# A change to a kernel

A Trainium2 kernel in raw Bass. Each change is traced through the code before it is run; then its result is given, and at the end why.

## The inputs

From the reference program:

~~~python
kernel_name = 'mk_macaron_d1_jaxref_r8_966a44'
_drawn_inputs = setup_inputs
def setup_inputs(seed: int=0):
    np.random.seed(seed)
    _w = jnp.asarray
    def _L0_attn_setup():
        import jax, jax.numpy as jnp
        import numpy as np
        HIDDEN = 256
        KEY_DIM = 256
        NUM_HEADS = 16
        EPS = 1e-05
        def rms_norm(x, w, eps=EPS):
            ms = jnp.mean(x * x, axis=-1, keepdims=True)
            return x * jax.lax.rsqrt(ms + eps) * w
        key = jax.random.key(seed)
        ks = jax.random.split(key, 6)
        bound = 1.0 / np.sqrt(HIDDEN)
        x = jax.random.normal(ks[0], (2, 256, HIDDEN), dtype=jnp.float32)
        rms_w = jnp.ones((HIDDEN,), dtype=jnp.float32)
        Wq = jax.random.uniform(ks[1], (HIDDEN, KEY_DIM), jnp.float32, -bound, bound)
        Wk = jax.random.uniform(ks[2], (HIDDEN, KEY_DIM), jnp.float32, -bound, bound)
        Wv = jax.random.uniform(ks[3], (HIDDEN, KEY_DIM), jnp.float32, -bound, bound)
        Wo = jax.random.uniform(ks[4], (KEY_DIM, HIDDEN), jnp.float32, -bound, bound)
        return {'x': x, 'rms_w': rms_w, 'Wq': Wq, 'Wk': Wk, 'Wv': Wv, 'Wo': Wo}
    _L0_attn_in = _L0_attn_setup()
    def _L0_ffn_setup():
        import jax, jax.numpy as jnp
        import numpy as np
        B, S, D, FF, E = (4, 256, 256, 1024, 2)
        key = jax.random.key(seed)
        k0, k1, k2, k3, k4 = jax.random.split(key, 5)
        s = 0.02
        return {'hidden_states': jax.random.normal(k0, (B, S, D), jnp.float32), 'gate_w': jax.random.normal(k1, (E, D), jnp.float32) * s, 'w_gate': jax.random.normal(k2, (E, FF, D), jnp.float32) * s, 'w_up': jax.random.normal(k3, (E, FF, D), jnp.float32) * s, 'w_down': jax.random.normal(k4, (E, D, FF), jnp.float32) * s}
    _L0_ffn_in = _L0_ffn_setup()
    _d = {'L0_attn_x': _L0_attn_in['x'], 'L0_attn_rms_w': _L0_attn_in['rms_w'], 'L0_attn_Wq': _L0_attn_in['Wq'], 'L0_attn_Wk': _L0_attn_in['Wk'], 'L0_attn_Wv': _L0_attn_in['Wv'], 'L0_attn_Wo': _L0_attn_in['Wo'], 'L0_ffn_gate_w': _L0_ffn_in['gate_w'], 'L0_ffn_w_gate': _L0_ffn_in['w_gate'], 'L0_ffn_w_up': _L0_ffn_in['w_up'], 'L0_ffn_w_down': _L0_ffn_in['w_down']}
    _x0 = _d['L0_attn_x']
    _d['L0_attn_x'] = jax.random.normal(jax.random.fold_in(jax.random.key(seed), 1), (8, 512, 256), dtype=_x0.dtype)
    del _x0
    return _d
def setup_inputs(seed=0):
    import zlib
    import numpy as np
    out = dict(_drawn_inputs(seed))
    spreads = {'L0_attn_rms_w': (1.0, 0.6)}
    factors = {'L0_attn_Wq': 8.0,
     'L0_attn_Wk': 8.0,
     'L0_attn_Wv': 2.836,
     'L0_attn_Wo': 2.777,
     'L0_ffn_gate_w': 5.196,
     'L0_ffn_w_gate': 3.817,
     'L0_ffn_w_up': 3.774,
     'L0_ffn_w_down': 3.773}
    for name, (base, spread) in spreads.items():
        noise = np.random.default_rng([zlib.crc32(name.encode()), seed]).standard_normal(out[name].shape)
        drawn = base * np.exp(spread * noise) if base else spread * noise
        out[name] = jnp.asarray(drawn.astype(out[name].dtype))
    for name, factor in factors.items():
        out[name] = (out[name] * factor).astype(out[name].dtype)
    return out
~~~

## The kernel

This version passes the check below. Parts that the changes do not touch are left out, as marked.

~~~python
from contextlib import ExitStack
import concourse.bass as bass
from concourse import mybir
F32 = mybir.dt.float32
F32R = mybir.dt.float32r
BF16 = mybir.dt.bfloat16
F16 = mybir.dt.float16
I32 = mybir.dt.int32
ALU = mybir.AluOpType
ACT = mybir.ActivationFunctionType
AX = mybir.AxisListType
P = 128
B, S, D = 8, 512, 256
E, FF = 2, 1024
H = 16
HD = D // H
T = S // P
KB = D // P
FB = FF // P
EPS = 1e-5
HUGE = 3e38
QPART = [0, 1, 0, 1]
KPART = [0, 0, 1, 1]
ROWS = HD * len(QPART)
MAX_ROWS = 3
MAX_AT_ROW = ROWS + 1
VW = 2 * HD + 1
HALVES = 2
HH = H // HALVES
GROUPS = 4
HG = H // GROUPS
PAIRS = HG // 2
ATTN_EXP = 5
MAX_SCALE = 2.0**15
TWO_SCALES = 2.0**113 * (1 + 0x7800 / 2**23)
WQ, WK, WV, WO = 0, D, 2 * D, 3 * D
QF = FB // 2
WE = 2 * 2 * KB * FF
DE = 2 * FB * D
XSCALE = 2.0**11
H_SCALE = 2.0**-54
PASSES = [[("first", 0)], [("first", 1)], [("first", 2), ("first", 3)], [("first", 4), ("first", 5)], [("second", 0)],
          [("second", 1)], [("first", 6)], [("first", 7), ("second", 2)], [("second", 3), ("second", 4)],
          [("second", 5)], [("second", 6)], [("second", 7)]]
ITEMS = [(n, i, what, b) for n, batches in enumerate(PASSES) for i, (what, b) in enumerate(batches)]
ITEM_OF = {(what, b): k for k, (n, i, what, b) in enumerate(ITEMS)}
SLOTS = [T * len(batches) + 1 for batches in PASSES]
ITEM_AT, SLOT_AT = [0], [0]
# ... lines 49 to 51 left out
UNITS = [(n, s, q) for n, slots in enumerate(SLOTS) for s in range(slots) for q in range(2)]
MAX_SLOTS = max(SLOTS)
PLACES = MAX_SLOTS * P
MAX_COUNT = 2**10
XBUFS = 6
ROUTES = 4
ONES_UNIT = 8
SPARE = [u for u, (n, s, q) in enumerate(UNITS)
         if q == 1 and n in (0, 1, len(PASSES) - 1) and (n, s) != (1, SLOTS[1] - 1)]
LAST_EARLY = max(u for u in SPARE if UNITS[u][0] < 2)
FIRST_LATE = min(u for u in SPARE if UNITS[u][0] >= 2)
S_FILLS = [[(0, 3, 0)], [(1, 3, 0)], [(0, 2, 0), (0, 0, 384)], [(1, 2, 0), (1, 0, 384)], [(0, 1, 0), (1, 1, 256)]]
ST_FILLS = [[(0, 0, 0)], [(1, 0, 0)], [(0, 1, 0), (0, 3, 384)], [(1, 1, 0), (1, 3, 384)], [(0, 2, 0), (1, 2, 256)]]
KINDS = len(S_FILLS)
FILLS = KINDS * PAIRS
PARTS = B * GROUPS
PROJ = [("q", 0), ("k", 0), ("v", 0), ("v", 1), ("q", 1), ("k", 1)]
NP = len(PROJ)
GU_PIECES, DOWN_PIECES = 8, 4
PIECES = GU_PIECES + DOWN_PIECES + KB
UNIT_POINTS = 6
SLOT_POINTS = 2 * UNIT_POINTS
PASS_AT = [SLOT_POINTS * at for at in SLOT_AT[:4]] + [336, 396, 462, 522, 630, 738, 798, 865]
PART_AT = 115
PART_POINTS = 21
FILL_POINTS = PART_POINTS / 10
LEAD = 33
PAIR_LAG = 9
NORM_AT = [-40, -39.5, -38.5, -36, -34, -32.4]
RESIDUAL_AT = -33
PROJ_AT = [-30.7, -28.2, -25.7, -23.2, -20.7, -18.2]
STORE_LAG = 1.0
QK_IN_AT = [-22, -16, -14, -14]
MAX_PARTS_AT = 21.5
ROW_MAX_AT = 24
SOFTMAX_AT = 31
PV_LAG = 3
OUT_AT = [122, 123.5, 125.5, 127.5]
ROUTE_STEPS = [("l_stats", 0, 0.0), ("l_stats", 1, 0.5), ("l_rstd", 0, 1.5), ("l_norm", 0, 4.0),
               ("l_split", 0, 6.0), ("l_dlogit", 0, 6.5), ("l_exp", 0, 10.5), ("l_prefix", 0, 11.0),
               ("l_pos", 0, 11.2), ("l_coef", 0, 13.0), ("l_scatter", 0, 14.5), ("l_load", 0, 19.0)]
START_AT = {("l_stats", 0): -60, ("l_stats", 1): -59.9, ("l_rstd", 0): -59.8, ("l_norm", 0): -59.7,
            ("l_split", 0): -59.6, ("l_dlogit", 0): -56.5, ("l_exp", 0): -56.4, ("l_prefix", 0): -55.9,
            ("l_pos", 0): -55.8, ("l_coef", 0): 20, ("l_scatter", 0): -55, ("l_load", 0): -54}
MAX_AT = [-59, -58, -57, -56, -55, -54, -53, -52, -51.2, -51, -46.8, -46.6]
SCALE_AT = [-50.5, 3.9, 23]
SPLIT_AT = [-50, -49, -48, -47, -46, 1.2, 2.2, 4, 5, 7, 13, 15, 26, 28]
def part_at(p, point):
    return PART_AT + PART_POINTS * p + point
def master():
    plan = []
    def put(at, *stage):
        plan.append((at, len(plan), stage))
    for u, (n, s, q) in enumerate(UNITS):
        p = PASS_AT[n] + SLOT_POINTS * s + UNIT_POINTS * q
        if s == 0 and q == 1:
            put(p, "flags", n)
        for kb in range(KB):
            put(p + kb, "gate", u, kb)
            put(p + 2 + kb, "up", u, kb)
            put(p + 10 + kb, "down", u, kb)
        put(p + 5.5, "h_split", u)
        if q:
            put(p + 11.3, "y_out", u // 2)
            put(p + 12.3, "y_store", u // 2)
    for k, (n, i, what, b) in enumerate(ITEMS):
        end = PASS_AT[n] + SLOT_POINTS * SLOTS[n] + 5.2 * i
        put(end + 8, "y_gather", k)
        put(end + 13, "x_update", k)
        at = PASS_AT[n] - LEAD - PAIR_LAG * (len(PASSES[n]) - 1 - i)
        if what == "second":
            at = max(at, part_at(GROUPS * b, OUT_AT[3] + 1))
        elif b >= 2:
            put(at - 8, "x_load", b)
        for stage, part, off in ROUTE_STEPS:
            if stage == "l_load":
                if i == len(PASSES[n]) - 1:
                    put(START_AT[stage, part] if n == 0 else at + off, stage, n)
            else:
                put(START_AT[stage, part] if n == 0 else at + off, stage, k, part)
    for w, at in enumerate(MAX_AT):
        put(at, "w_max", w)
    for k, at in enumerate(SCALE_AT):
# ... lines 135 to 138 left out
    for b in range(B):
        first = GROUPS * b
        norm = [("stats", b, 0), ("stats", b, 1), ("rstd", b), ("norm", b), ("transpose", b, "attn", 0),
                ("transpose", b, "attn", 1)]
        for where, stage in zip(NORM_AT, norm):
            put(part_at(first, where), *stage)
        put(part_at(first, RESIDUAL_AT), "residual", b)
        for m in range(NP):
            put(part_at(first, PROJ_AT[m]), "proj", b, m)
            put(part_at(first, PROJ_AT[m] + STORE_LAG), "qk_store", b, m)
        out = [("transpose", b, "o", 0), ("transpose", b, "o", 1), ("out_proj", b, 0), ("out_proj", b, 1)]
        for where, stage in zip(OUT_AT, out):
            put(part_at(first, where), *stage)
    for p in range(PARTS):
        put(part_at(p, QK_IN_AT[p % GROUPS]), "qk_in", p)
        for f in range(FILLS):
            put(part_at(p, f * FILL_POINTS), "scores", p, f)
            at = part_at(p, SOFTMAX_AT + (f + 0.5) * FILL_POINTS)
            put(at, "scores_t", p, f)
            put(at, "exp", p, f)
            put(at + FILL_POINTS, "p_lo", p, f)
            put(at + PV_LAG * FILL_POINTS - 0.2, "pv", p, f)
            if f % KINDS == KINDS - 1:
                put(at + PV_LAG * FILL_POINTS + 0.8, "o_norm", p, f // KINDS)
        put(part_at(p, MAX_PARTS_AT), "max_parts", p)
        put(part_at(p, ROW_MAX_AT), "row_max", p)
    return [stage for _, _, stage in sorted(plan)]
class Links:
    def __init__(self, eng, sem):
        self.eng, self.sem, self.n = eng, sem, 0
    def __call__(self, ins):
        self.n += 1
        ins.then_inc(self.sem, 1)
        self.eng.wait_ge(self.sem, self.n)
def macaron(nc, x, rms_w, gate_w, w_gate, w_up, w_down, w_attn, out):
    with ExitStack() as ctx:
        def sb(name, shape, dt):
            return ctx.enter_context(nc.sbuf_tensor(name, shape, dt))
        def bank(name):
            return ctx.enter_context(nc.psum_tensor(name, [P, S], F32))
        def sem(name):
            return ctx.enter_context(nc.semaphore(name))
        def sems(name, n):
            return [sem(f"{name}{i}") for i in range(n)]
        w16 = sb("w16", [P, E * WE], F16)
        wd16 = sb("wd16", [P, E * DE], F16)
        wa_hi = sb("wa_hi", [P, KB, 4 * D], F32R)
        wa_lo = sb("wa_lo", [P, KB, 4 * D], F32R)
        x_buf = [sb(f"x_buf{n}", [P, T, D], F32) for n in range(XBUFS)]
        o_buf = sb("o_buf", [P, T, D], F32)
        xn_f = sb("xn_f", [P, T, D], F32)
        xs = sb("xs", [P, T, 2, D], F16)
        x_t = [sb(f"x_t{n}", [P, 2 * KB * PLACES], F16) for n in range(2)]
        ys = [sb(f"ys{n}", [P, D], F32) for n in range(2)]
        yt = sb("yt", [P, T, D], F32)
        xt_hi = sb("xt_hi", [P, KB, S], F32R)
        xt_lo = sb("xt_lo", [P, KB, S], F32R)
        hid = sb("hid", [P, 2, S], F32)
        h_hi = sb("h_hi", [P, 2, S], F16)
        h_lo = sb("h_lo", [P, 2, S], BF16)
        qt = sb("qt", [P, H, S], F16)
        kt = sb("kt", [P, H, S], F16)
        v_parts = [sb(f"v_parts{n}", [P, T, H, VW], F16) for n in range(2)]
        area = sb("area", [P, 11 * S], F32)
        xn = area[:, 0:T * D].rearrange("p (i d) -> p i d", i=T)
        qk_parts = area[:, 2 * S:4 * S].bitcast(F16).rearrange("p (c r n) -> p c r n", c=2, r=2)
        p_f32 = area[:, 4 * S:7 * S].rearrange("p (r n) -> p r n", r=3)
        p_f16 = area[:, 7 * S:11 * S].bitcast(F16).rearrange("p (k r n) -> p k r n", k=2, r=4)
        p_hi, p_lo = p_f16[:, 0], p_f16[:, 1]
        ident = sb("ident", [P, P], F32)
# ... lines 209 to 213 left out
        w_diff = sb("w_diff", [P, D], F32)
        rms_col = sb("rms_col", [P, KB], F32)
        minus_half = sb("minus_half", [P, T], F32)
        junk = sb("junk", [P, D], BF16)
# ... lines 218 to 224 left out
        row_min = sb("row_min", [P, 2, HG, T], F32)
# ... lines 226 to 248 left out
        w_max1 = sb("w_max1", [P, 3], F32)
        wa_max = sb("wa_max", [P, KB], F32)
        rms_abs = sb("rms_abs", [P, KB], F32)
        w_top = sb("w_top", [1, 1], F32)
        w_exp = sb("w_exp", [1, 2], I32)
# ... lines 254 to 263 left out
        qk_scratch = nc.dram_tensor("qk_scratch", [2 * HALVES, 2, HH, HD, S], F16, kind="Internal").ap()
        max_scratch = nc.dram_tensor("max_scratch", [GROUPS, MAX_ROWS * HG * T, P], F16, kind="Internal").ap()
        x_sorted = [nc.dram_tensor(f"x_sorted{n}", [PLACES, 2 * D], F16, kind="Internal").ap() for n in range(2)]
        y_sorted = [nc.dram_tensor(f"y_sorted{n}", [PLACES, D], F32, kind="Internal").ap() for n in range(2)]
        w_in = sems("w_in", PIECES)
        small_in, x_in, x_out = sem("small_in"), sems("x_in", B), sems("x_out", B)
        max_saved, max_in = sem("max_saved"), sem("max_in")
        qk_saved, qk_loaded = sems("qk_saved", HALVES), sems("qk_loaded", GROUPS)
        zeroed, scattered, xt_loaded = sems("zeroed", 2), sem("scattered"), sem("xt_loaded")
        y_saved, gathered = sems("y_saved", 2), sem("gathered")
        const_ready, ones_ready, diff_ready = sem("const_ready"), sem("ones_ready"), sem("diff_ready")
        zero_ready, v_ones_ready = sem("zero_ready"), sem("v_ones_ready")
        w_sum_done, w_max_done, w_top_done, w_two_done, w_scale_done = (
            sem("w_sum_done"), sem("w_max_done"), sem("w_top_done"), sem("w_two_done"), sem("w_scale_done"))
        w_two_out = sem("w_two_out")
        w_hi_done, w_ready = sem("w_hi_done"), sem("w_ready")
        l_stats, l_rstd, l_xn, l_hi, l_lo = sem("l_stats"), sem("l_rstd"), sem("l_xn"), sem("l_hi"), sem("l_lo")
        l_dlogit, l_exp, l_prefix, l_pos = sem("l_dlogit"), sem("l_exp"), sem("l_prefix"), sem("l_pos")
        stats_done, rstd_done, res_scale_done = sem("stats_done"), sem("rstd_done"), sem("res_scale_done")
# ... lines 283 to 286 left out
        h_hi_done, h_lo_done = sem("h_hi_done"), sem("h_lo_done")
        down_done, y_copied, x_updated = sem("down_done"), sem("y_copied"), sem("x_updated")
        proj_done, part1_done, part2_done = sem("proj_done"), sem("part1_done"), sem("part2_done")
        s_done, max_done, max_parts_done, mt_done, max_rows_done = (
# ... lines 291 to 296 left out
        def flat(ap):
            return ap.rearrange("p a b -> p (a b)")
        def w_at(kind, part, kb, f):
            return ((kind * 2 + part) * KB + kb) * FF + f
        def wd_at(part, f):
            return (part * FB + f) * D
# ... lines 303 to 323 left out
        halves = (range(T // 2), range(T // 2, T))
        def x_of(b):
            return x_buf[b % XBUFS]
        sets = {st[1:3]: n for n, st in enumerate([st for st in order if st[0] == "transpose" and st[3] == 0])}
        free, last = {}, None
        for st in order:
# ... lines 330 to 337 left out
        def lo_of(f):
            if f % KINDS == KINDS - 1:
                return lo_pool_done, f // KINDS + 1
            return lo_done, f - f // KINDS + 1
        def y_stores(n, parity):
            return 16 * ((SLOT_AT[n + 1] + 1 - parity) // 2)
        def gate_bank(u):
            return ps_s if u in SPARE else ps_g
        def up_bank(u):
            return ps_st if u in SPARE else ps_u
        def bank_user(u):
            same = [v for v in range(max(u - 2, 0), u) if (v in SPARE) == (u in SPARE)]
            return same[-1] if same else None
        def x_t_of(n):
            return x_t[n % 2][:, 0:2 * KB * P * SLOTS[n]].rearrange("p (c t) -> p c t", c=2 * KB)
        block = ctx.enter_context(nc.Block())
        @block.sync
        def _(sp):
            def batch_view(ap, b):
                return ap[b].rearrange("(i p) d -> p i d", p=P)
            sp.dma_start(x_of(0)[:], batch_view(x, 0)).then_inc(x_in[0], 16)
            sp.dma_start(o_buf[:, 0:E, :], gate_w.partition_broadcast(P)).then_inc(small_in, 16)
            sp.dma_start(rms_col[:], rms_w).then_inc(small_in, 16)
            def zero(n, blocks):
                for i in blocks:
                    sp.dma_start(x_sorted[n][i * P:(i + 1) * P, :], yt[:, 0, :].bitcast(F16)).then_inc(zeroed[n], 16)
            for w in range(PIECES):
                sp.dma_start(stage[w], raw[w]).then_inc(w_in[w], 16)
                if w == GU_PIECES // 2 - 1:
                    sp.wait_ge(zero_ready, 1)
                    zero(0, range(SLOTS[0]))
                elif w == GU_PIECES + DOWN_PIECES - 1:
                    sp.dma_start(x_of(1)[:], batch_view(x, 1)).then_inc(x_in[1], 16)
            for st in order:
                what = st[0]
                if what == "x_load":
                    b = st[1]
                    if b >= XBUFS:
                        sp.wait_ge(x_out[b - XBUFS], 16)
                    elif b >= 3:
                        sp.wait_ge(w_ready, PIECES)
                    sp.dma_start(x_of(b)[:], batch_view(x, b)).then_inc(x_in[b], 16)
                elif what == "l_load":
                    n = st[1]
                    sp.wait_ge(scattered, 64 * ITEM_AT[n + 1])
                    if n >= 2:
                        sp.wait_ge(u_done, 2 * SLOT_AT[n - 1])
                    sp.dma_start_transpose(x_t_of(n), x_sorted[n % 2][0:P * SLOTS[n], :]).then_inc(xt_loaded, 16)
                    if n == 0:
                        zero(1, range(MAX_SLOTS))
                        zero(0, range(SLOTS[0], MAX_SLOTS))
                elif what == "x_update" and ITEMS[st[1]][2] == "second":
                    k = st[1]
                    b = ITEMS[k][3]
                    sp.wait_ge(x_updated, k + 1)
                    sp.dma_start(batch_view(out, b), x_of(b)[:]).then_inc(x_out[b], 16)
                elif what == "qk_store" and PROJ[st[2]][0] != "v":
                    b, m = st[1:]
                    kind, g = PROJ[m]
                    c = "qk".index(kind)
                    sp.wait_ge(part2_done, NP * b + m + 1)
                    sp.dma_start(qk_scratch[2 * g + c].rearrange("r h d t -> (h d) r t"),
                                 qk_parts[:, c]).then_inc(qk_saved[g], 16)
                elif what == "qk_in":
                    p = st[1]
                    b, r = p // GROUPS, p % GROUPS
                    g = r * HALVES // GROUPS
                    sp.wait_ge(qk_saved[g], 32 * (b + 1))
                    if b == 0:
                        sp.wait_ge(ones_ready, 1)
                    else:
                        sp.wait_ge(st_done, FILLS * (p - GROUPS + 1))
                    to = slice(HG * r, HG * r + HG)
                    of = slice(HG * r - HH * g, HG * r - HH * g + HG)
                    for n in range(len(QPART)):
                        rows = slice(HD * n, HD * n + HD)
                        sp.dma_start(qt[rows, to, :], qk_scratch[2 * g, QPART[n], of].rearrange(
                            "h d t -> d h t")).then_inc(qk_loaded[r], 16)
                        sp.dma_start(kt[rows, to, :], qk_scratch[2 * g + 1, KPART[n], of].rearrange(
                            "h d t -> d h t")).then_inc(qk_loaded[r], 16)
                elif what == "row_max":
                    p = st[1]
                    g = p % GROUPS
                    heads = slice(HG * g, HG * g + HG)
                    sp.wait_ge(max_rows_done, p + 1)
                    sp.dma_start(max_scratch[g], max_rows[:]).then_inc(max_saved, 16)
                    sp.wait_ge(max_saved, 16 * (p + 1))
                    sp.dma_start(qt[MAX_AT_ROW:MAX_AT_ROW + MAX_ROWS, heads].rearrange("r h t -> r (h t)"),
                                 max_scratch[g].rearrange("(r n) s -> r (n s)", r=MAX_ROWS)).then_inc(max_in, 16)
            for b in range(B):
                sp.wait_ge(x_out[b], 16)
        @block.gpsimd
        def _(pool):
            link = Links(pool, pool_link)
            pool.memset(yt[:, 0, :], 0.0).then_inc(zero_ready, 1)
            link(pool.memset(ident[:], 0.0))
            link(pool.affine_select(out=ident[:], in_=ident[:], compare_op=ALU.not_equal, fill=1.0,
                                    base=0, pattern=[[-1, P]], channel_multiplier=1))
            link(pool.memset(ones[:], 1.0))
            link(pool.affine_select(out=upper[:], in_=ones[:], compare_op=ALU.is_ge, fill=0.0,
                                    base=-1, pattern=[[1, P]], channel_multiplier=-1))
            for n in range(2):
                link(pool.iota(from_top_i[:], pattern=[[-P, T]], base=P * (T * (n + 1) + 1) - 1, channel_multiplier=-1))
                link(pool.tensor_copy(from_top[n][:], from_top_i[:]))
# ... lines 442 to 452 left out
            for st in order:
# ... lines 454 to 468 left out
                elif what == "l_scatter":
# ... lines 470 to 473 left out
                    if p == 0:
                        pool.wait_ge(zeroed[0], 16 * SLOTS[0])
                    elif p < 3:
                        pool.wait_ge(zeroed[p % 2], 16 * MAX_SLOTS)
                    if p >= 2:
                        pool.wait_ge(xt_loaded, 16 * (p - 1))
                    for i in range(T):
                        pool.indirect_dma_start(
                            x_sorted[p % 2], bass.IndirectOffsetOnAxis(ap=place[n % ROUTES][:, i:i + 1], axis=0),
                            xs[:, i].rearrange("p a d -> p (a d)"), None).then_inc(scattered, 16)
                elif what == "y_gather":
                    n = st[1]
                    p = ITEMS[n][0]
                    for parity in range(2):
                        pool.wait_ge(y_saved[parity], y_stores(p, parity))
                    if n:
                        pool.wait_ge(x_updated, n)
                    else:
                        for parity in range(2):
                            pool.wait_ge(zeroed[parity], 16 * MAX_SLOTS)
                    for i in range(T):
                        pool.indirect_dma_start(
                            yt[:, i, :], None, y_sorted[p % 2][0:P * SLOTS[p], :],
                            bass.IndirectOffsetOnAxis(ap=place[n % ROUTES][:, i:i + 1], axis=0)
                        ).then_inc(gathered, 16)
                elif what == "rstd":
                    b = st[1]
                    pool.wait_ge(stats_done, b + 1)
                    mean, var = mean_var[:, :, 0], mean_var[:, :, 1]
                    pool.tensor_scalar(tmp_pool[:, 1, :], var, 1.0 + EPS, EPS * EPS, ALU.mult, ALU.add)
                    pool.tensor_scalar(tmp_pool[:, 0, :], var, EPS, None, ALU.add)
                    link(pool.tensor_scalar(minus_mean[:], mean, -1.0, None, ALU.mult))
                    link(pool.tensor_tensor(scales[:, 1], tmp_pool[:, 1], minus_half[:], ALU.pow))
                    pool.tensor_tensor(shifts[:, 1], scales[:, 1], minus_mean[:], ALU.mult).then_inc(rstd_done, 1)
                    link(pool.tensor_tensor(scales[:, 0], tmp_pool[:, 0], minus_half[:], ALU.pow))
                    pool.tensor_tensor(shifts[:, 0], scales[:, 0], minus_mean[:], ALU.mult)
                    pool.tensor_scalar(res_scale[:], scales[:, 0], 1.0, None,
                                       ALU.add).then_inc(res_scale_done, 1)
                elif what == "ones":
# ... lines 513 to 517 left out
                elif what == "h_split":
                    u = st[1]
                    pool.wait_ge(h_hi_done, u + 1)
                    for c in (slice(0, S // 2), slice(S // 2, S)):
                        pool.tensor_tensor(h_lo[:, u % 2, c], hid[:, u % 2, c], h_hi[:, u % 2, c],
                                           ALU.subtract).then_inc(h_lo_done, 1)
                elif what == "p_lo" and st[2] % KINDS == KINDS - 1:
# ... lines 525 to 529 left out
        def _(act):
            for st in order:
# ... lines 532 to 551 left out
                elif what == "l_norm":
                    n = st[1]
                    act.wait_ge(l_rstd, n + 1)
                    if n:
                        act.wait_ge(l_lo, n)
                        act.wait_ge(l_dlogit, n)
                    src = x_of(ITEMS[n][3])
                    for i in range(T):
                        ins = act.activation(xn_f[:, i, :], src[:, i, :], ACT.Identity,
# ... lines 561 to 563 left out
                    n = st[1]
                    act.wait_ge(l_xn, n + 1)
                    if n:
                        act.wait_ge(scattered, 64 * n)
                    act.activation(xs[:, :, 0, :], xn_f[:], ACT.Copy).then_inc(l_hi, 1)
                elif what == "l_exp":
                    n = st[1]
                    act.wait_ge(l_dlogit, n + 1)
                    act.activation(e_abs[:], neg_abs[:], ACT.Exp, scale=1.0 / XSCALE).then_inc(l_exp, 1)
                elif what == "gate" and st[2] == KB - 1:
                    u = st[1]
                    act.wait_ge(g_done, u + 1)
                    if u == 0:
                        act.wait_ge(w_scale_done, 1)
                        act.wait_ge(w_sum_done, DOWN_PIECES)
                    if u >= 2:
                        act.wait_ge(h_lo_done, 2 * u - 2)
                    act.activation(hid[:, u % 2, :], gate_bank(u)[:], ACT.Tanh, scale=g_scale[:]).then_inc(tanh_done, 1)
                elif what == "h_split":
                    u = st[1]
                    act.wait_ge(h_done, u + 1)
                    if u >= 2:
                        act.wait_ge(down_done, u - 1)
                    act.activation(h_hi[:, u % 2], hid[:, u % 2, :], ACT.Copy).then_inc(h_hi_done, 1)
                elif what == "y_out":
                    g = st[1]
                    act.wait_ge(down_done, 2 * g + 2)
                    if g >= 2:
                        act.wait_ge(y_saved[g % 2], 16 * (g // 2))
                    act.activation(ys[g % 2][:], ps_y[:, 0:D], ACT.Copy).then_inc(y_copied, 1)
                elif what == "y_store":
                    g = st[1]
                    n, s, _ = UNITS[2 * g]
                    act.wait_ge(y_copied, g + 1)
                    if s == 0 and n >= 2:
                        act.wait_ge(gathered, 64 * ITEM_AT[n - 1])
                    act.dma_start(y_sorted[n % 2][s * P:(s + 1) * P, :], ys[g % 2][:]).then_inc(y_saved[g % 2], 16)
                elif what == "norm":
                    b = st[1]
                    act.wait_ge(rstd_done, b + 1)
                    if b:
                        act.wait_ge(t_done, 2 * sets[b - 1, "attn"] + 2)
                    else:
                        act.wait_ge(w_ready, GU_PIECES + DOWN_PIECES)
                    for i in range(T):
                        ins = act.activation(xn[:, i, :], x_of(b)[:, i, :], ACT.Identity,
                                             bias=shifts[:, 1, i:i + 1], scale=scales[:, 1, i:i + 1])
                    ins.then_inc(xn_ready, 1)
# ... lines 612 to 619 left out
                elif what == "proj":
# ... lines 621 to 623 left out
                    if kind == "v":
                        if b == 0:
                            act.wait_ge(v_ones_ready, 2)
                        if b >= 2:
                            act.wait_ge(pv_done, GROUPS * FILLS * (b - 1))
                        act.activation(v_parts[b % 2][:, 2 * g:2 * g + 2, :, 0:HD],
                                       ps_m[:].rearrange("p (i h d) -> p i h d", i=2, h=H),
# ... lines 631 to 656 left out
        def _(dve):
# ... lines 658 to 661 left out
            for st in order:
# ... lines 663 to 742 left out
                elif what == "l_dlogit":
# ... lines 744 to 753 left out
                    p, i = ITEMS[n][0:2]
                    dve.tensor_scalar(sel0[i][:, 0:T], dlogit[:], 0.0, None, ALU.is_ge)
                    dve.scalar_tensor_tensor(out=high_place[:], in0=dlogit[:], scalar=0.0,
                                             in1=from_top[len(PASSES[p]) - 1 - i][:], op0=ALU.is_lt, op1=ALU.mult)
                    dve.scalar_tensor_tensor(out=neg_abs[:], in0=dlogit[:], scalar=-1.0, in1=dlogit[:],
                                             op0=ALU.mult, op1=ALU.min).then_inc(l_dlogit, 1)
                elif what == "l_pos":
                    n = st[1]
                    r = n % ROUTES
                    dve.wait_ge(l_dlogit, n + 1)
                    dve.wait_ge(l_prefix, n + 1)
                    if n >= ROUTES:
                        dve.wait_ge(gathered, 64 * (n - ROUTES + 1))
                    p, i = ITEMS[n][0:2]
                    ins = dve.tensor_tensor(place[r][:], high_place[:], ps_m[:, 0:T], ALU.add)
                    if i == len(PASSES[p]) - 1:
                        ins = dve.tensor_copy(low_count[p % 3][:], ps_m[0:1, T:T + 1])
                    ins.then_inc(l_pos, 1)
                elif what == "l_coef":
                    n = st[1]
                    r = n % ROUTES
                    dve.wait_ge(l_exp, n + 1)
                    link(dve.tensor_scalar(prob[:], e_abs[:], 1.0, y_scale[:], ALU.add, ALU.mult))
                    link(dve.reciprocal(coef[r][:], prob[:]))
                elif what == "x_update":
                    n = st[1]
                    b = ITEMS[n][3]
                    dve.wait_ge(gathered, 64 * (n + 1))
                    for i in range(T):
                        ins = dve.scalar_tensor_tensor(out=x_of(b)[:, i, :], in0=yt[:, i, :],
                                                       scalar=coef[n % ROUTES][:, i:i + 1], in1=x_of(b)[:, i, :],
                                                       op0=ALU.mult, op1=ALU.add)
                    ins.then_inc(x_updated, 1)
                elif what == "up" and st[2] == KB - 1:
                    u = st[1]
                    h = hid[:, u % 2, :]
                    dve.wait_ge(tanh_done, u + 1)
                    dve.scalar_tensor_tensor(out=h, in0=h, scalar=1.0, in1=gate_bank(u)[:], op0=ALU.add,
                                             op1=ALU.mult).then_inc(gated, 1)
                    dve.wait_ge(gated, u + 1)
                    dve.wait_ge(u_done, u + 1)
                    dve.scalar_tensor_tensor(out=h, in0=h, scalar=H_SCALE, in1=up_bank(u)[:], op0=ALU.mult,
                                             op1=ALU.mult).then_inc(h_done, 1)
                elif what == "stats":
                    b, part = st[1:]
                    if part == 0:
                        dve.wait_ge(x_updated, ITEM_OF["first", b] + 1)
                    for i in halves[part]:
                        ins = dve.bn_stats(bn6[:, i, :], x_of(b)[:, i, :])
                    if part:
                        link(ins)
# ... lines 805 to 831 left out
                        ins = dve.tensor_tensor(v_parts[b % 2][:, 2 * g:2 * g + 2, :, HD:2 * HD],
                                                ps_m[:].rearrange("p (i h d) -> p i h d", i=2, h=H),
                                                v_parts[b % 2][:, 2 * g:2 * g + 2, :, 0:HD], ALU.subtract)
                    else:
                        c = "qk".index(kind)
                        ins = dve.scalar_tensor_tensor(out=qk_parts[:, c, 1, :], in0=ps_m[:],
                                                       scalar=-1.0 if kind == "q" else 1.0, in1=qk_parts[:, c, 0, :],
                                                       op0=ALU.mult, op1=ALU.subtract)
                    ins.then_inc(part2_done, 1)
                elif what == "scores":
                    p, f = st[1:]
                    dve.wait_ge(s_done, FILLS * p + f + 1)
                    h = 2 * (f // KINDS)
                    minima = row_min[:, p % 2, h:h + 2]
                    if f % KINDS == KINDS - 1:
                        ins = dve.tensor_reduce(minima[:, :, 1], ps_s[:].rearrange("p (h n) -> p h n", h=2),
                                                AX.X, ALU.min)
                    else:
                        for hh, i, at in S_FILLS[f % KINDS]:
                            ins = dve.tensor_reduce(minima[:, hh, i:i + 1], ps_s[:, at:at + P * (i + 1)],
                                                    AX.X, ALU.min)
                    ins.then_inc(max_done, 1)
                elif what == "max_parts":
                    p = st[1]
                    dve.wait_ge(max_done, FILLS * (p + 1))
                    if p:
                        dve.wait_ge(mt_done, p)
                    minima = row_min[:, p % 2].rearrange("p h i -> p (h i)")
                    link(dve.tensor_scalar(max_parts[:, 0, :], minima, -1.0 / MAX_SCALE, None, ALU.mult))
                    link(dve.scalar_tensor_tensor(out=max_rest[:], in0=minima, scalar=-1.0 / MAX_SCALE, in1=max_parts[:, 0, :],
                                                  op0=ALU.mult, op1=ALU.subtract))
                    link(dve.tensor_copy(max_parts[:, 1, :], max_rest[:]))
                    dve.tensor_tensor(max_parts[:, 2, :], max_rest[:], max_parts[:, 1, :],
                                      ALU.subtract).then_inc(max_parts_done, 1)
                elif what == "p_lo" and st[2] % KINDS < KINDS - 1:
                    f = FILLS * st[1] + st[2]
                    dve.wait_ge(exp_done, f + 1)
# ... lines 869 to 886 left out
                elif what == "out_proj":
                    b, g = st[1:]
                    dve.wait_ge(wo_done, 2 * b + g + 1)
                    dve.tensor_tensor(flat(x_of(b)[:, 2 * g:2 * g + 2, :]), ps_m[:],
                                      flat(x_of(b)[:, 2 * g:2 * g + 2, :]), ALU.add).then_inc(x_c_ready, 1)
        @block.tensor
        def _(pe):
            def three(out_ap, a, b, first, last, check=True):
                n = len(a)
                for i in range(n):
                    (a_hi, a_lo), (b_hi, b_lo) = a[i], b[i]
                    for j, (l, r) in enumerate(((a_hi, b_hi), (a_hi, b_lo), (a_lo, b_hi))):
                        ins = pe.matmul(out_ap, l, r, start=first and i == 0 and j == 0,
                                        stop=last and i == n - 1 and j == 2, skip_group_check=not check)
                return ins
            count, expert = {}, {}
            def gate_up(u, kind, part, kb, f):
                n, s, _ = UNITS[u]
                at = w_at(kind, part, kb, f * P)
                if s in (0, SLOTS[n] - 1):
                    at += WE * (s > 0)
                    return w16[:, at:at + P]
                return w16[:, bass.ds(expert[n, s] + at, P)]
            def down(u, part, f):
                n, s, _ = UNITS[u]
                at = wd_at(part, f)
                if s in (0, SLOTS[n] - 1):
                    at += DE * (s > 0)
                    return wd16[:, at:at + D]
                return wd16[:, bass.ds(expert[n, s] // 2 + at, D)]
            for st in order:
# ... lines 918 to 944 left out
                elif what in ("gate", "up"):
# ... lines 946 to 950 left out
                    if kb == 0:
                        if u == 0:
                            pe.wait_ge(w_ready, KB * (kind + 1))
                        elif u == 2:
                            pe.wait_ge(w_ready, GU_PIECES)
                        if s == 0 and q == 0 and what == "gate":
                            pe.wait_ge(xt_loaded, 16 * (n + 1))
                            pe.wait_ge(l_pos, ITEM_AT[n + 1])
                        if bank_user(u) is not None:
                            pe.wait_ge(gated if what == "gate" else h_done, bank_user(u) + 1)
                        elif u == FIRST_LATE:
                            pe.wait_ge(*((max_done, FILLS * PARTS) if what == "gate" else (exp_done, FILLS * PARTS)))
                    tokens = slice(s * P, (s + 1) * P)
                    x_hi, x_lo = x_t_of(n)[:, kb, tokens], x_t_of(n)[:, KB + kb, tokens]
# ... lines 965 to 971 left out
                    if kb == KB - 1:
                        ins.then_inc(g_done if what == "gate" else u_done, 1)
                elif what == "down":
                    u, part = st[1:]
# ... lines 976 to 992 left out
                elif what == "transpose":
                    b, kind, kb = st[1:]
                    if kb == 0:
                        if kind == "o":
                            pe.wait_ge(o_normed, GROUPS * PAIRS * (b + 1))
                        else:
                            pe.wait_ge(xn_ready, b + 1)
# ... lines 1000 to 1022 left out
                elif what == "scores":
                    p, f = st[1:]
                    if f == 0:
                        pe.wait_ge(qk_loaded[p % GROUPS], 128 * (p // GROUPS + 1))
                    if FILLS * p + f:
                        pe.wait_ge(max_done, FILLS * p + f)
# ... lines 1029 to 1089 left out
def kernel(L0_attn_x, L0_attn_rms_w, L0_attn_Wq, L0_attn_Wk, L0_attn_Wv, L0_attn_Wo, L0_ffn_gate_w,
# ... lines 1091 to 1094 left out
    def rows(w):
        w = np.asarray(w)
        w = w.reshape(*w.shape[:-2], w.shape[-2] // P, P, w.shape[-1])
        return np.ascontiguousarray(np.moveaxis(w, -2, 0))
# ... lines 1099 to 1109 left out
    args = [nc.dram_tensor(n, a.shape, mybir.dt.from_np(a.dtype), kind="ExternalInput").ap()
            for n, a in arrays.items()]
    args.append(nc.dram_tensor("out", (B, S, D), F32, kind="ExternalOutput").ap())
# ... lines 1113 to 1116 left out
~~~

## The check

Each version is built for the chip and then run in the instruction-level simulator with its race detector on. The run must end, and the outputs must be finite and agree with the reference within bounds. A version can fail by a data race, a semaphore race, a deadlock, NaN or inf, wrong values, a read of memory that it has not written, or a refusal by the build. The simulator fills memory that was never written with NaN and refuses most reads of bytes that still belong to an earlier tile. The race detector takes semaphore waits and drains, with what follows from them, as order. Queue order serves between TensorE's matmuls and transposes, except in the row-tile case below; on another engine it does not order a compute instruction's write after an earlier compute instruction's read, whatever the distance. It also counts as data races, when nothing orders them, two engines on one PSUM bank and 32-partition quadrant, reads included; two matmuls from different row tiles of one tiling mode into one bank and quadrant; and two Pool instructions in which different Q7 cores both read or both write the same 16 partitions, the cores being counted from each operand's start partition. A wait on an engine's compute instruction covers its earlier compute instructions. Most reads of SBUF or PSUM bytes last written under another tensor's name are refused, padding included.

## Change 1, to the kernel above

~~~diff
--- before.py
+++ after.py
@@ -86,6 +86,12 @@
 ROW_MAX_AT = 24
 SOFTMAX_AT = 31
 PV_LAG = 3
+ROW_MIN_LAG = 0.0
+HID_LAG = 0.0
+TANH_LAG = 0.0
+EXP_LAG = 0.0
+GATHER_LAG = 8
+UPDATE_LAG = 13
 OUT_AT = [122, 123.5, 125.5, 127.5]
 ROUTE_STEPS = [("l_stats", 0, 0.0), ("l_stats", 1, 0.5), ("l_rstd", 0, 1.5), ("l_norm", 0, 4.0),
                ("l_split", 0, 6.0), ("l_dlogit", 0, 6.5), ("l_exp", 0, 10.5), ("l_prefix", 0, 11.0),
@@ -110,14 +116,19 @@
             put(p + kb, "gate", u, kb)
             put(p + 2 + kb, "up", u, kb)
             put(p + 10 + kb, "down", u, kb)
+        put(p + 1 + TANH_LAG, "tanh", u)
+        put(p + 3 + HID_LAG, "hid", u)
         put(p + 5.5, "h_split", u)
         if q:
             put(p + 11.3, "y_out", u // 2)
             put(p + 12.3, "y_store", u // 2)
     for k, (n, i, what, b) in enumerate(ITEMS):
         end = PASS_AT[n] + SLOT_POINTS * SLOTS[n] + 5.2 * i
-        put(end + 8, "y_gather", k)
-        put(end + 13, "x_update", k)
+        put(end + GATHER_LAG, "y_gather", k)
+        at = end + UPDATE_LAG
+        if what == "first":
+            at = min(at, part_at(GROUPS * b, NORM_AT[0]) - 1)
+        put(at, "x_update", k)
         at = PASS_AT[n] - LEAD - PAIR_LAG * (len(PASSES[n]) - 1 - i)
         if what == "second":
             at = max(at, part_at(GROUPS * b, OUT_AT[3] + 1))
@@ -153,9 +164,10 @@
         put(part_at(p, QK_IN_AT[p % GROUPS]), "qk_in", p)
         for f in range(FILLS):
             put(part_at(p, f * FILL_POINTS), "scores", p, f)
+            put(part_at(p, f * FILL_POINTS) + ROW_MIN_LAG, "row_min", p, f)
             at = part_at(p, SOFTMAX_AT + (f + 0.5) * FILL_POINTS)
             put(at, "scores_t", p, f)
-            put(at, "exp", p, f)
+            put(at + EXP_LAG, "exp", p, f)
             put(at + FILL_POINTS, "p_lo", p, f)
             put(at + PV_LAG * FILL_POINTS - 0.2, "pv", p, f)
             if f % KINDS == KINDS - 1:
@@ -190,7 +202,7 @@
         xs = sb("xs", [P, T, 2, D], F16)
         x_t = [sb(f"x_t{n}", [P, 2 * KB * PLACES], F16) for n in range(2)]
         ys = [sb(f"ys{n}", [P, D], F32) for n in range(2)]
-        yt = sb("yt", [P, T, D], F32)
+        yt = [sb(f"yt{n}", [P, T, D], F32) for n in range(2)]
         xt_hi = sb("xt_hi", [P, KB, S], F32R)
         xt_lo = sb("xt_lo", [P, KB, S], F32R)
         hid = sb("hid", [P, 2, S], F32)
@@ -270,7 +282,7 @@
         max_saved, max_in = sem("max_saved"), sem("max_in")
         qk_saved, qk_loaded = sems("qk_saved", HALVES), sems("qk_loaded", GROUPS)
         zeroed, scattered, xt_loaded = sems("zeroed", 2), sem("scattered"), sem("xt_loaded")
-        y_saved, gathered = sems("y_saved", 2), sem("gathered")
+        y_saved, gathered = sems("y_saved", 2), sems("gathered", 2)
         const_ready, ones_ready, diff_ready = sem("const_ready"), sem("ones_ready"), sem("diff_ready")
         zero_ready, v_ones_ready = sem("zero_ready"), sem("v_ones_ready")
         w_sum_done, w_max_done, w_top_done, w_two_done, w_scale_done = (
@@ -360,7 +372,7 @@
             sp.dma_start(rms_col[:], rms_w).then_inc(small_in, 16)
             def zero(n, blocks):
                 for i in blocks:
-                    sp.dma_start(x_sorted[n][i * P:(i + 1) * P, :], yt[:, 0, :].bitcast(F16)).then_inc(zeroed[n], 16)
+                    sp.dma_start(x_sorted[n][i * P:(i + 1) * P, :], yt[0][:, 0, :].bitcast(F16)).then_inc(zeroed[n], 16)
             for w in range(PIECES):
                 sp.dma_start(stage[w], raw[w]).then_inc(w_in[w], 16)
                 if w == GU_PIECES // 2 - 1:
@@ -429,7 +441,7 @@
         @block.gpsimd
         def _(pool):
             link = Links(pool, pool_link)
-            pool.memset(yt[:, 0, :], 0.0).then_inc(zero_ready, 1)
+            pool.memset(yt[0][:, 0, :], 0.0).then_inc(zero_ready, 1)
             link(pool.memset(ident[:], 0.0))
             link(pool.affine_select(out=ident[:], in_=ident[:], compare_op=ALU.not_equal, fill=1.0,
                                     base=0, pattern=[[-1, P]], channel_multiplier=1))
@@ -486,16 +498,16 @@
                     p = ITEMS[n][0]
                     for parity in range(2):
                         pool.wait_ge(y_saved[parity], y_stores(p, parity))
-                    if n:
-                        pool.wait_ge(x_updated, n)
-                    else:
+                    if n >= 2:
+                        pool.wait_ge(x_updated, n - 1)
+                    elif n == 0:
                         for parity in range(2):
                             pool.wait_ge(zeroed[parity], 16 * MAX_SLOTS)
                     for i in range(T):
                         pool.indirect_dma_start(
-                            yt[:, i, :], None, y_sorted[p % 2][0:P * SLOTS[p], :],
+                            yt[n % 2][:, i, :], None, y_sorted[p % 2][0:P * SLOTS[p], :],
                             bass.IndirectOffsetOnAxis(ap=place[n % ROUTES][:, i:i + 1], axis=0)
-                        ).then_inc(gathered, 16)
+                        ).then_inc(gathered[n % 2], 16)
                 elif what == "rstd":
                     b = st[1]
                     pool.wait_ge(stats_done, b + 1)
@@ -570,7 +582,7 @@
                     n = st[1]
                     act.wait_ge(l_dlogit, n + 1)
                     act.activation(e_abs[:], neg_abs[:], ACT.Exp, scale=1.0 / XSCALE).then_inc(l_exp, 1)
-                elif what == "gate" and st[2] == KB - 1:
+                elif what == "tanh":
                     u = st[1]
                     act.wait_ge(g_done, u + 1)
                     if u == 0:
@@ -596,7 +608,8 @@
                     n, s, _ = UNITS[2 * g]
                     act.wait_ge(y_copied, g + 1)
                     if s == 0 and n >= 2:
-                        act.wait_ge(gathered, 64 * ITEM_AT[n - 1])
+                        for parity in range(2):
+                            act.wait_ge(gathered[parity], 64 * ((ITEM_AT[n - 1] + 1 - parity) // 2))
                     act.dma_start(y_sorted[n % 2][s * P:(s + 1) * P, :], ys[g % 2][:]).then_inc(y_saved[g % 2], 16)
                 elif what == "norm":
                     b = st[1]
@@ -763,7 +776,7 @@
                     dve.wait_ge(l_dlogit, n + 1)
                     dve.wait_ge(l_prefix, n + 1)
                     if n >= ROUTES:
-                        dve.wait_ge(gathered, 64 * (n - ROUTES + 1))
+                        dve.wait_ge(gathered[n % 2], 64 * ((n - ROUTES) // 2 + 1))
                     p, i = ITEMS[n][0:2]
                     ins = dve.tensor_tensor(place[r][:], high_place[:], ps_m[:, 0:T], ALU.add)
                     if i == len(PASSES[p]) - 1:
@@ -778,13 +791,13 @@
                 elif what == "x_update":
                     n = st[1]
                     b = ITEMS[n][3]
-                    dve.wait_ge(gathered, 64 * (n + 1))
+                    dve.wait_ge(gathered[n % 2], 64 * (n // 2 + 1))
                     for i in range(T):
-                        ins = dve.scalar_tensor_tensor(out=x_of(b)[:, i, :], in0=yt[:, i, :],
+                        ins = dve.scalar_tensor_tensor(out=x_of(b)[:, i, :], in0=yt[n % 2][:, i, :],
                                                        scalar=coef[n % ROUTES][:, i:i + 1], in1=x_of(b)[:, i, :],
                                                        op0=ALU.mult, op1=ALU.add)
                     ins.then_inc(x_updated, 1)
-                elif what == "up" and st[2] == KB - 1:
+                elif what == "hid":
                     u = st[1]
                     h = hid[:, u % 2, :]
                     dve.wait_ge(tanh_done, u + 1)
@@ -838,7 +851,7 @@
                                                        scalar=-1.0 if kind == "q" else 1.0, in1=qk_parts[:, c, 0, :],
                                                        op0=ALU.mult, op1=ALU.subtract)
                     ins.then_inc(part2_done, 1)
-                elif what == "scores":
+                elif what == "row_min":
                     p, f = st[1:]
                     dve.wait_ge(s_done, FILLS * p + f + 1)
                     h = 2 * (f // KINDS)
~~~

### Trace

1. Hunks in diff order.
 - New constants: four zero lags, `GATHER_LAG = 8`, `UPDATE_LAG = 13`.
 - `master`: new stages `tanh` at `p + 1`, `hid` at `p + 3`, `row_min` at the point of `scores`. `x_update` for "first" items gets a `min`, and `exp` gets `EXP_LAG`.
 - `yt` becomes two SBUF tensors `yt0`, `yt1` of `[P, T, D]` F32.
 - `gathered` becomes two semaphores.
 - `zero` and the Pool memset use `yt[0]`.
 - `y_gather`: new `x_updated` threshold, destination `yt[n % 2]`, semaphore `gathered[n % 2]`.
 - ACT: handler renamed from the last `gate` to `tanh`. `y_store` waits on both parities.
 - DVE: `l_pos` and `x_update` use the parity semaphore. The handler for the last `up` becomes `hid`, and the one for `scores` becomes `row_min`.

2. Does the renaming change the order on any queue? `KB` is 2, so the old ACT work sat at `("gate", u, 1)`, point p+1, and `tanh` sits at p+1+0.0. The old DVE work sat at `("up", u, 1)`, point p+3, and `hid` sits at p+3+0.0. `row_min` directly follows its `scores` in insertion and has the same point. The tie-breaker is insertion order, and each new entry is inserted beside the old one, within the same `u` or `(p, f)`. The engine sequences are therefore unchanged. The handlers read `u = st[1]` or `p, f = st[1:]`, which fit the new tuples.

3. Can the `min` pull `x_update` ahead of DVE work that its gather needs? `SLOTS` is 5,5,9,9,5,5,5,9,9,5,5,5. The cap is 115+84b-40-1 = 74+84b.
 - b=0: end 60, 73 against 74.
 - b=1: 133 against 158.
 - b=2: 241 against 242.
 - b=3: 246.2 against 326.
 - b=4: 349 against 410; b=5: 354.2 against 494.
 - b=6: 535 against 578; b=7: 643 against 662.
 
 The cap never bites, so the schedule stays as it was and no new deadlock arises from it.

4. Is the destination of gather n free? Gather n writes `yt[n % 2]`, last read by update n-2. `pool.wait_ge(x_updated, n - 1)` counts updates 0 to n-2. For n=2 it waits for 1, which is update 0. For n=15 it waits for 14, which is updates 0 to 13. For n=1, `yt[1]` has had no earlier user. For n=0, the memset and the zeroing reads of `yt[0][:, 0, :]` are covered by `zeroed[parity]` at `16 * MAX_SLOTS`. The overwrite is ordered in every case.

5. Can increments of two items meet one wait on `gathered[n % 2]`? Items n and n+2 share it. Gather n+2 waits for `x_updated >= n+1`, and update n has itself waited for `64 * (n // 2 + 1)`, so the earlier item is complete before the later one begins. Update 0 waits for 64 on parity 0, update 1 for 64 on parity 1, update 15 for 64*8=512 on parity 1. Eight items per parity give 512. The Trainium skill warns that two DMAs in flight on one semaphore can satisfy a partial count; here the four DMAs of one item are waited for in full.

6. Are the other readers of `gathered` right? In `l_pos`, n=4 waits on parity 0 for 64, meaning gather 0; n=5 waits on parity 1 for 64, meaning gather 1; n=15 needs gather 11, and 64*((11)//2+1)=384 is six odd items 1,3,5,7,9,11. In `y_store`, pass 2 has `ITEM_AT[1]` = 1, giving 64 and 0, so item 0. Pass 3 has `ITEM_AT[2]` = 2, giving 64 and 64. Pass 11 has `ITEM_AT[10]` = 14 items, giving 448 and 448. These match the gathers of pass n-2 and before.

7. Does the weaker `x_updated` wait remove order used elsewhere? `coef` is rewritten by DVE in `l_coef`, but `link(dve.tensor_scalar(prob[:], ...))` precedes the reciprocal, and its wait covers earlier DVE work, including update n-4. `place` is covered in step 6. `y_sorted` reuse is covered by `y_store`.

8. Does the second `yt` fit? It adds 4*256*4 = 4096 bytes per partition. Printed SBUF tensors, in bytes:
 - `w16` 32768, `wd16` 16384: 49152.
 - `wa_hi`, `wa_lo` 8192 each: 65536.
 - `x_buf` 6*4096: 90112.
 - `o_buf`, `xn_f`, `xs` 4096 each: 102400.
 - `x_t` 2*(4*1152*2)=18432: 120832.
 - `ys` 2048: 122880.
 - old `yt` 4096: 126976.
 - `xt_hi`, `xt_lo` 8192 together: 135168.
 - `hid` 4096, `h_hi` and `h_lo` 4096 together: 143360.
 - `qt`, `kt` 16384 each: 176128.
 - `v_parts` 2*4*16*33*2=8448: 184576.
 - `area` 11*512*4=22528: 207104.
 - `ident` 512, `w_diff` 1024, `junk` 512: 209152.
 - `rms_col` 8, `minus_half` 16, `row_min` 128, `w_max1` 12, `wa_max` 8, `rms_abs` 8, `w_top` 4, `w_exp` 8: 209344.
 
 The unprinted tensors, such as `ones`, `upper`, `place` and `coef`, only add to this.

9. Which limit applies? The Trainium skill's SBUF page gives 224 KiB active less 16 KiB of descriptor scratch, about 208 KiB or 212992 bytes. Before the change the printed sum leaves 3648 bytes for the unprinted tensors. After it the printed tensors alone reach 213440, which is 448 over. No printed tensor was shrunk or removed in exchange. The construction of `nc` lies in left-out lines of `kernel`, so a smaller scratch region cannot be excluded, but no printed line shows one.

10. Weighing. Semaphore counts, buffer reuse and queue order all close. The space sum does not: it exceeds the stated room on every schedule and would be met at allocation, before any run. The forecast is a refusal by the build for lack of SBUF, with the unprinted scratch setting as the main doubt.

Verdict before the run: the build refuses it (chance of passing: 27 in 100).

### Result

The version passed the check.

## Why change 1 passed

A near version failed with a semaphore race:

~~~text
SemaphoreRace: DVE (I-6430) waits for semaphore $145 gathered >= 192, which can be met by Pool (I-1057) (incremented it to 144), Pool (I-1060) (incremented it to 160), Pool (I-1063) (incremented it to 176), Pool (I-1066) (incremented it to 192) and also by Pool (I-1060) (incremented it to 160), Pool (I-1063) (incremented it to 176), Pool (I-1066) (incremented it to 192), Pool (I-1075) (incremented it to 208): on hardware the wait may pass after either.
~~~

From that version to this one:

~~~diff
--- before.py
+++ after.py
@@ -283,5 +283,5 @@
         qk_saved, qk_loaded = sems("qk_saved", HALVES), sems("qk_loaded", GROUPS)
         zeroed, scattered, xt_loaded = sems("zeroed", 2), sem("scattered"), sem("xt_loaded")
-        y_saved, gathered = sems("y_saved", 2), sem("gathered")
+        y_saved, gathered = sems("y_saved", 2), sems("gathered", 2)
         const_ready, ones_ready, diff_ready = sem("const_ready"), sem("ones_ready"), sem("diff_ready")
         zero_ready, v_ones_ready = sem("zero_ready"), sem("v_ones_ready")
@@ -508,5 +508,5 @@
                             yt[n % 2][:, i, :], None, y_sorted[p % 2][0:P * SLOTS[p], :],
                             bass.IndirectOffsetOnAxis(ap=place[n % ROUTES][:, i:i + 1], axis=0)
-                        ).then_inc(gathered, 16)
+                        ).then_inc(gathered[n % 2], 16)
                 elif what == "rstd":
                     b = st[1]
@@ -609,5 +609,6 @@
                     act.wait_ge(y_copied, g + 1)
                     if s == 0 and n >= 2:
-                        act.wait_ge(gathered, 64 * ITEM_AT[n - 1])
+                        for parity in range(2):
+                            act.wait_ge(gathered[parity], 64 * ((ITEM_AT[n - 1] + 1 - parity) // 2))
                     act.dma_start(y_sorted[n % 2][s * P:(s + 1) * P, :], ys[g % 2][:]).then_inc(y_saved[g % 2], 16)
                 elif what == "norm":
@@ -776,5 +777,5 @@
                     dve.wait_ge(l_prefix, n + 1)
                     if n >= ROUTES:
-                        dve.wait_ge(gathered, 64 * (n - ROUTES + 1))
+                        dve.wait_ge(gathered[n % 2], 64 * ((n - ROUTES) // 2 + 1))
                     p, i = ITEMS[n][0:2]
                     ins = dve.tensor_tensor(place[r][:], high_place[:], ps_m[:, 0:T], ALU.add)
@@ -791,5 +792,5 @@
                     n = st[1]
                     b = ITEMS[n][3]
-                    dve.wait_ge(gathered, 64 * (n + 1))
+                    dve.wait_ge(gathered[n % 2], 64 * (n // 2 + 1))
                     for i in range(T):
                         ins = dve.scalar_tensor_tensor(out=x_of(b)[:, i, :], in0=yt[n % 2][:, i, :],
~~~

The riskiest point is that gather n may now run beside gather n-1, because `pool.wait_ge(x_updated, n - 1)` asks only for updates 0 to n-2.

In the near version every gather incremented one `gathered`. The failing DVE wait for 192 is likely update 2 (`64 * (n + 1)`); `l_pos` of item 6 asks for the same value. Gather 2 raises the count from 128 to 192. Gather 3, cleared by `x_updated >= 2`, can add its 16 early. The message shows this: 144 to 192, or 160 to 208 with Pool I-1075.

Here `.then_inc(gathered[n % 2], 16)` separates neighbours. Gathers that share a semaphore are two apart. Gather n+2 waits for `x_updated >= n + 1`, hence for update n, which waited for `64 * (n // 2 + 1)`. Each threshold therefore has one set of increments. The same Pool wait protects `yt[n % 2]`, last read by update n-2.

The deciding rule is behind the message: a wait must not be reachable through an increment that it did not count and that is ordered neither after the wait nor after the increments that it counted. The Trainium skill's DMA page gives the hardware reason: two DMAs in flight on one semaphore can fill the count early.

The trace in hindsight. Steps 9 and 10 went wrong. Step 9 took "about 208 KiB or 212992 bytes" as the build's limit; step 10 said that the excess "would be met at allocation, before any run".

The additions recount correctly: 209344 printed bytes before, 213440 after, and the left-out tensors only add. Yet the build accepted it, so the limit in force is above 212992. That disagrees with the skill page's 224 KiB less 16 KiB as applied here; 213440 is still below 224 KiB (229376). Where the room comes from is not shown.

Step 9 had itself noted that the construction of `nc` was unprinted, so neither the full total nor the limit could be formed and no refusal followed.

Steps 3 to 6 recount correctly: the cap never bites (73 against 74, 241 against 242), and eight items per parity reach 512. Step 5 closed the race that the near version had. Those steps supported a pass.

To carry over. When double buffering lets two gathers be in flight, check, for each wait on a completion semaphore, that every gather that increments this semaphore and that it does not count is ordered after that wait or after the gathers that it counts. Do not forecast a space refusal when part of the total and the allocator's limit are unprinted and the printed tensors alone are still below 224 KiB.
